# A change to a kernel

A Trainium2 kernel in raw Bass. Each change is traced through the code before it is run; then its result is given, and at the end why.

## The inputs

From the reference program:

~~~python
kernel_name = 'mk_gnn_ffn_d2_gnn_r8_d41df2'
~~~

The reference program's inputs, by name, type and shape:

~~~text
x: float32 [6250, 256]
src: int32 [100000]
dst: int32 [100000]
edge_weight: float32 [100000]
L0_gnn_W0: float32 [256, 256]
L0_gnn_as0: float32 [4, 64]
L0_gnn_ad0: float32 [4, 64]
L0_gnn_b0: float32 [256]
L0_gnn_W1: float32 [256, 256]
L0_gnn_as1: float32 [4, 64]
L0_gnn_ad1: float32 [4, 64]
L0_gnn_b1: float32 [256]
L0_gnn_W2: float32 [256, 256]
L0_gnn_as2: float32 [4, 64]
L0_gnn_ad2: float32 [4, 64]
L0_gnn_b2: float32 [256]
L0_ffn_Wr: float32 [256, 8]
L0_ffn_W1s: float32 [256, 1024]
L0_ffn_b1s: float32 [1024]
L0_ffn_W2s: float32 [1024, 256]
L0_ffn_b2s: float32 [256]
L0_ffn_W1p: float32 [8, 256, 1024]
L0_ffn_b1p: float32 [8, 1024]
L0_ffn_W2p: float32 [8, 1024, 256]
L0_ffn_b2p: float32 [8, 256]
L1_gnn_W1: float32 [256, 256]
L1_gnn_b1: float32 [256]
L1_gnn_W2: float32 [256, 256]
L1_gnn_b2: float32 [256]
L1_ffn_sW1: float32 [256, 256]
L1_ffn_sb1: float32 [256]
L1_ffn_sW2: float32 [256, 128]
L1_ffn_sb2: float32 [128]
L1_ffn_sW3: float32 [128, 256]
L1_ffn_sb3: float32 [256]
L1_ffn_eW1: float32 [4, 256, 128]
L1_ffn_eb1: float32 [4, 128]
L1_ffn_eW2: float32 [4, 128, 64]
L1_ffn_eb2: float32 [4, 64]
L1_ffn_eW3: float32 [4, 64, 256]
L1_ffn_eb3: float32 [4, 256]
L1_ffn_gW: float32 [256, 4]
L1_ffn_gb: float32 [4]
~~~

## The kernel

This version passes the check below. Parts that the changes do not touch are left out, as marked.

~~~python
from contextlib import ExitStack
import numpy as np
import concourse.bass as bass
from concourse import mybir
F32 = mybir.dt.float32
I32 = mybir.dt.int32
U32 = mybir.dt.uint32
BF16 = mybir.dt.bfloat16
ALU = mybir.AluOpType
ACT = mybir.ActivationFunctionType
AX = mybir.AxisListType
P = 128
D = 256
NN = 6250
NE = 100000
NT = -(-NN // P)
NP = NT * P
EC = -(-NE // P)
EP = EC * P
H = 4
HD = D // H
# ... lines 22 to 24 left out
FAR = 1 << 22
TROWS = EC + 2
GMAX = 1024
GC = GMAX // P
W = 4
GP = 7
GB = W * GP
NG = -(-EC // GB)
# ... lines 33 to 43 left out
RW = D + H
AW = D + 2 * H
HB = H * GB
TB = NG * GB
UT = 7
NB = NT // UT
# ... lines 50 to 55 left out
SHG = -(-NP // GS)
MAXG = SHG + 2 * NP // GS + E0
FT0 = F0 // P
class Kit:
    def __init__(self, nc):
        self.nc, self.n = nc, 0
    def stage(self):
        return Stage(self)
class Stage(ExitStack):
    def __init__(self, kit):
        super().__init__()
        self.kit, self.sems = kit, []
    def sb(self, name, shape, dt=F32):
        self.kit.n += 1
        return self.enter_context(self.kit.nc.sbuf_tensor(f"{name}_{self.kit.n}", shape, dt))
    def ps(self, name, shape, dt=F32):
        self.kit.n += 1
        n = int(np.prod(shape[1:]))
        whole = self.enter_context(self.kit.nc.psum_tensor(f"{name}_{self.kit.n}", [P, -(-n // 512) * 512], dt))
        view = whole[0:shape[0], 0:n]
        if len(shape) == 2:
            return view
        names = "abcd"[:len(shape) - 1]
        return view.rearrange(f"p ({' '.join(names)}) -> p {' '.join(names)}", **dict(zip(names, shape[1:])))
    def sem(self, name):
        self.kit.n += 1
        if not self.sems:
            self.callback(self.zero_sems)
        s = self.kit.nc.alloc_semaphore(f"{name}_{self.kit.n}")
        self.sems.append(s)
        return s
    def pool_sem(self, name):
        self.kit.n += 1
        return self.kit.nc.alloc_semaphore(f"{name}_{self.kit.n}")
# ... lines 90 to 93 left out
            def _(pool):
                for s in self.sems:
                    pool.sem_clear(s)
        for s in self.sems:
            nc.release_semaphore(s)
class Chain:
    def __init__(self, eng, sem):
        self.eng, self.sem, self.n = eng, sem, 0
    def link(self, ins):
        self.n += 1
        ins.then_inc(self.sem, 1)
        self.eng.wait_ge(self.sem, self.n)
def ds(start, size=1):
    return bass.ds(start, size)
def constants(nc, kit, c):
    with kit.stage() as st:
# ... lines 110 to 113 left out
        with nc.Block() as block:
            @block.gpsimd
            def _(pool):
                nc.gpsimd.memset(c.ident[:, :], 0.0).then_inc(zeroed, 1)
                nc.gpsimd.memset(c.ones[:, :], 1.0).then_inc(made, 1)
                pool.wait_ge(zeroed, 1)
                nc.gpsimd.affine_select(out=c.ident[:, :], in_=c.ident[:, :], compare_op=ALU.not_equal,
                                        fill=1.0, base=0, pattern=[[-1, P]], channel_multiplier=1
                                        ).then_inc(made, 1)
                nc.gpsimd.iota(iota_i[:, :], pattern=[[1, P + 1]], base=0, channel_multiplier=0
                               ).then_inc(counted, 1)
            @block.vector
            def _(dve):
                dve.wait_ge(counted, 1)
                nc.vector.tensor_copy(c.iota[:, :], iota_i[:, :]).then_inc(made, 1)
def step_tables(nc, kit, c, a):
    with kit.stage() as st:
        sb, ps, sem = st.sb, st.ps, st.sem
        dst_i = sb("dst_i", [P, EC], I32)
        prev_i = sb("prev_i", [P, EC], I32)
        next_i = sb("next_i", [P, EC], I32)
# ... lines 135 to 141 stand in the diff
        grown = sb("grown", [P, NT])
        came = sb("came", [P, NT])
# ... lines 144 to 147 left out
        gnum_i = sb("gnum_i", [P, GC], I32)
        gnum = sb("gnum", [P, GC])
        le = sb("le", [P, NT])
        tn = sb("tn", [P, GC])
# ... lines 152 to 156 left out
        zsp = sb("zsp", [P, EC * 8])
        rows_i = sb("rows_i", [P, GC, P], I32)
        rows_d = sb("rows_d", [P, GC, P], I32)
        rows_w = sb("rows_w", [P, GC, P])
        rows_s = sb("rows_s", [P, GC, P])
# ... lines 162 to 167 stand in the diff
        numbered = sem("numbered")
        table = sem("table")
        filled = sem("filled")
        counted = sem("counted")
        summed = sem("summed")
        chosen = sem("chosen")
        fetched = st.pool_sem("fetched")
        lined = sem("lined")
        cleared = sem("cleared")
        laid = sem("laid")
# ... lines 178 to 184 stand in the diff
                sp.dma_start(dst_i[:, :], a["dst"][1:1 + EP].rearrange("(p j) -> p j", p=P)).then_inc(loaded, 16)
                sp.dma_start(prev_i[:, :], a["dst"][0:EP].rearrange("(p j) -> p j", p=P)).then_inc(loaded, 16)
# ... lines 187 to 192 stand in the diff
                    sp.dma_start(rows[:, 0:ROWC, :], of[0:full].rearrange("(k p q) -> p k q", p=P, q=P)
                                 ).then_inc(lined, 16)
# ... lines 195 to 201 stand in the diff
                for f in range(empty.shape[0]):
                    sp.dma_start(empty[f, :, :], zsp[:, 0:width]).then_inc(filled, 16)
                few = (SHG + 2 * NP // GS) * GS
                sp.dma_start(c.slots_out[few:, :].rearrange("(p r) d -> p (r d)", p=P),
                             zsp[:, 0:((MAXG + 1) * GS - few) // P * D]).then_inc(filled, 16)
                sp.wait_ge(filled, (empty.shape[0] + 2) * 16)
            @block.gpsimd
# ... lines 209 to 216 stand in the diff
            @block.vector
            def _(dve):
                ch = Chain(dve, dve_own)
# ... lines 220 to 226 stand in the diff
                ch.link(v.tensor_tensor(c.goes_on[:, :], dst_f[:, :], oth_f[:, :], ALU.is_equal))
                ch.link(v.tensor_scalar(c.pen_fwd[:, :], c.goes_on[:, :], 1.0, BIG, ALU.subtract, ALU.mult))
                ch.link(v.tensor_copy(oth_f[:, :], next_i[:, :]))
                ch.link(v.tensor_tensor(junk[:, :], dst_f[:, :], oth_f[:, :], ALU.is_equal))
                ch.link(v.tensor_scalar(c.pen_bwd[:, :], junk[:, :], 1.0, BIG, ALU.subtract, ALU.mult))
# ... lines 232 to 246 stand in the diff
                ch.link(v.tensor_scalar(gs[:, :], gs[:, :], float(W), None, ALU.mult))
                for k in range(GC):
                    ch.link(v.tensor_scalar(le[:, :], gs[:, :], gnum[:, k:k + 1], None, ALU.is_le, ALU.add,
                                            accum_out=tn[:, k:k + 1]))
# ... lines 251 to 277 left out
                ch.link(v.tensor_scalar(le[:, 0:NT - 1], pair_f[:, 1:NT], un[:, 3:4], None, ALU.is_lt, ALU.add,
                                        accum_out=cols[:, 0:1]))
# ... lines 280 to 282 left out
                ch.link(v.tensor_scalar(le[:, 0:NT - 1], pair_f[:, 1:NT], un[:, 3:4], None, ALU.is_lt, ALU.add,
                                        accum_out=cols[:, 2:3]))
# ... lines 285 to 287 left out
                v.nop().then_inc(unit_col, 1)
                dve.wait_ge(unit_row, 1)
                ch.link(v.tensor_copy(c.steps[:, :], pcol[0:1, P:3 * P]))
# ... lines 291 to 298 stand in the diff
                dve.wait_ge(fetched, GC * 16)
                ch.link(v.tensor_copy(rows_r[:, :, :], rows_d[:, :, :]))
                for k in range(GC):
                    ins = v.tensor_scalar(rows_r[:, k, :], rows_r[:, k, :], tmp[:, k:k + 1], None, ALU.subtract)
                ch.link(ins)
                v.nop().then_inc(laid, 1)
                for b in range(GC // 4):
                    dve.wait_ge(turned, b + 1)
                    for j, to in enumerate((c.idx, c.drel, c.ew)):
                        n = min(to.shape[1] - b * 4 * P, 4 * P)
# ... lines 309 to 318 stand in the diff
                                     start=True, stop=True)
                for j in range(3):
                    ins = nc.tensor.matmul(punit[:, j, :], cols[:, j:j + 1], c.ident[:, :], start=True, stop=True)
                ins.then_inc(unit_row, 1)
                pe.wait_ge(laid, 1)
                for b in range(GC // 4):
                    if b:
                        pe.wait_ge(kept, b)
                    for m, rows in enumerate((rows_s, rows_r, rows_w)):
# ... lines 328 to 413 stand in the diff
def norm_stage(nc, kit, c, a, X, add, outs, want):
    project, turn = want == "project", want != "rows"
    with kit.stage() as st:
        sb, ps, sem = st.sb, st.ps, st.sem
# ... lines 418 to 426 left out
        loaded = st.pool_sem("loaded")
        read = sem("read")
        own = sem("own")
        summed = sem("summed")
        normed = sem("normed")
        turned = sem("turned")
        kept = sem("kept")
        rowed = sem("rowed")
        stored = sem("stored")
        passed = [sem(f"passed{k}") for k in range(4)]
        if project:
# ... lines 438 to 440 left out
            prod = sem("prod")
            hkept = sem("hkept")
            spread = st.pool_sem("spread")
# ... lines 444 to 446 left out
        with nc.Block() as block:
# ... lines 448 to 467 left out
                def _(pool):
                    with pool.Fori(0, NB) as i:
                        pool.wait_ge(read, i + 1)
                        pool.sem_inc(passed[3], 1)
                        pool.dma_start(xin[:, ds((i & 1) * UT, UT), :], a["x"][ds(i * (UT * P), UT * P), :].rearrange(
                            "(k p) d -> p k d", p=P)).then_inc(loaded, 16)
                        pool.wait_ge(loaded, (i + 1) * 16)
                        pool.sem_inc(passed[3], 1)
            if want in ("rows", "both"):
                @block.sync
                def _(sp):
                    with sp.Fori(0, NB) as i:
                        if want == "rows":
                            sp.wait_ge(normed, (i + 1) * UT)
                        else:
                            sp.wait_ge(rowed, i + 2)
                        sp.dma_start(outs["rows"][ds(i * (UT * P), UT * P), :].rearrange("(k p) d -> p k d", p=P),
                                     outs["rows_sb"][:, ds(i * UT, UT), :]).then_inc(stored, 16)
                    sp.wait_ge(stored, 16 * NB)
# ... lines 487 to 499 left out
            def _(dve):
# ... lines 501 to 503 left out
                with dve.Fori(0, NB) as i:
                    o = i * 3
                    tiles = ds(i * UT, UT)
# ... lines 507 to 554 left out
            def _(act):
# ... lines 556 to 558 left out
                def part(i, steps):
                    for k in steps:
# ... lines 561 to 565 left out
                        if k < UT:
# ... lines 567 to 571 left out
                            nc.scalar.activation(to, pT[k % 2][:, :, :], ACT.Copy).then_inc(kept, 1)
                        if project and k:
                            m = k - 1
                            act.wait_ge(prod, i * UT + (m + 1 + UT))
# ... lines 576 to 578 left out
                            nc.scalar.activation(c.logit[:, ds(i * UT + m), :].rearrange("p o d -> p (o d)"),
                                                 pH[m % 2][:, D:D + 2 * H], ACT.Copy).then_inc(hkept, 1)
# ... lines 581 to 593 left out
            if turn:
                @block.tensor
                def _(pe):
                    pe.sem_inc(turned, UT)
                    if project:
                        pe.sem_inc(prod, UT)
                    with pe.Fori(0, NB) as i:
                        for k in range(UT + project):
                            if k < UT:
# ... lines 603 to 608 left out
                                ins.then_inc(turned, 1)
                            if project and k:
# ... lines 611 to 614 left out
                                for h in range(2):
# ... lines 616 to 678 stand in the diff
        none = sb("none", [H, TB * P - EP])
        cut = sb("cut", [1, 2, NG, 1])
        least = sb("least", [HB, 2, NG])
        turned = sb("turned", [NG, 2, HB])
# ... lines 683 to 688 stand in the diff
                for k, pen in enumerate((c.pen_fwd, c.pen_bwd)):
# ... lines 690 to 692 left out
                sp.dma_start(c.d_rows[:, EP:TB * P], none[:, :]).then_inc(loaded, 16)
                sp.wait_ge(stored, 48)
                for k in range(2):
                    at = c.pens[k:k + 1, :].rearrange("o (m e) -> o m e", m=NG)
                    last = k * (GB * P - 1)
# ... lines 698 to 700 left out
                for h in range(H):
                    for k in range(2):
                        sp.dma_start(c.penT[h * GB:(h + 1) * GB, k, :, :],
                                     c.pens[k, :].rearrange("(m b q) -> b m q", b=GB, q=P)).then_inc(loaded, 16)
                sp.wait_ge(kept, 1)
# ... lines 706 to 727 stand in the diff
        sb, ps, sem = st.sb, st.ps, st.sem
# ... lines 729 to 740 left out
        both, gone = sb("both", [P, 2, 2 * H]), sb("gone", [P, 2, H])
# ... lines 742 to 747 left out
        pw = ps("pw", [P, 2, H, GB])
        scale = ps("scale", [P, 2, H])
        landed = [[st.pool_sem(f"landed{h}_{k}") for k in range(2)] for h in range(2)]
        index_put = sem("index_put")
        picked = sem("picked")
        turned, ended, rowed, rkept, carried = sem("turned"), sem("ended"), sem("rowed"), sem("rkept"), sem("carried")
        lowered, exped, firsts, paid = sem("lowered"), sem("exped"), sem("firsts"), sem("paid")
        link = sem("link")
# ... lines 756 to 761 left out
        own = free[:, 0:EC * H].rearrange("p (j h) -> p j h", h=H)
        node = free[:, OWN * AW:OWN * AW + EC * H].rearrange("p (h j) -> p h j", h=H)
# ... lines 764 to 766 left out
        weighed, cleared, summed, kept = sem("weighed"), sem("cleared"), sem("summed"), sem("kept")
        differed, scaled = sem("differed"), sem("scaled")
        passed = [sem(f"passed{k}") for k in range(4)]
# ... lines 770 to 1034 left out
        sb, ps, sem = st.sb, st.ps, st.sem
# ... lines 1036 to 1040 left out
        wps = ps("wps", [P, 2, GB])
# ... lines 1042 to 1050 left out
        summed = sem("summed")
        kept = sem("kept")
        passed = [sem(f"passed{k}") for k in range(4)]
# ... lines 1054 to 1178 left out
        sb, ps, sem = st.sb, st.ps, st.sem
# ... lines 1180 to 1188 left out
        loaded = [sem(f"loaded{i}") for i in range(NB)]
        stored = [sem(f"stored{k}") for k in range(UT)]
        own, fin_made, turned = sem("own"), sem("fin_made"), sem("turned")
        differed, exped = sem("differed"), sem("exped")
        kept, prod, hkept = sem("kept"), sem("prod"), sem("hkept")
        spread = st.pool_sem("spread")
        passed = [sem(f"passed{k}") for k in range(4)]
# ... lines 1196 to 1200 left out
                def _(pool):
                    for t in range(NT):
                        pool.wait_ge(hkept, t + 1 + UT)
                        first_terms(pool, c, t).then_inc(spread, 16)
                    pool.wait_ge(spread, 16 * NT)
# ... lines 1206 to 1252 left out
                def _(sp):
                    for i in range(NB):
                        sp.dma_start(own_row[:, i * UT:(i + 1) * UT, :], table[i * (UT * P):(i + 1) * (UT * P), 0:D]
                                     .rearrange("(k p) d -> p k d", p=P)).then_inc(loaded[i], 16)
                    for i in range(NB):
                        sp.wait_ge(loaded[i], 16)
                @block.scalar
                def _(act):
                    act.wait_ge(differed, 1)
                    nc.scalar.activation(part[:, :, :, :], gone[:, :, :, :], ACT.Exp).then_inc(exped, 1)
# ... lines 1263 to 1323 left out
        sb, ps, sem = st.sb, st.ps, st.sem
# ... lines 1325 to 1328 left out
        junk = sb("junk", [P, D])
        squares = sb("squares", [P, D])
        fin_made, turned, kept = sem("fin_made"), sem("turned"), sem("kept")
        prod, hkept, made, squared = sem("prod"), sem("hkept"), sem("made"), sem("squared")
# ... lines 1333 to 1335 left out
            def _(sp):
                for i in range(NB):
                    sp.dma_start(outs["sbuf"][:, i * UT:(i + 1) * UT, :],
                                 table[i * UT * P:(i + 1) * UT * P, :].rearrange("(k p) d -> p k d", p=P)
                                 ).then_inc(emb_in, 16)
                    sp.wait_ge(emb_in, (i + 1) * 16)
# ... lines 1342 to 1405 left out
        sb, ps, sem = st.sb, st.ps, st.sem
        lt = sb("lt", [E, UT * P])
# ... lines 1408 to 1416 left out
        prod, kept, turned, put, own = sem("prod"), sem("kept"), sem("turned"), sem("put"), sem("own")
        asked, given, passed = sem("asked"), sem("given"), sem("passed")
# ... lines 1419 to 1491 left out
            def _(act):
                act.wait_ge(asked, 1)
                nc.scalar.activation(ex[:, :, :], ex[:, :, :], ACT.Exp).then_inc(given, 1)
                act.wait_ge(asked, 2)
                nc.scalar.activation(dd[:, :, :], dd[:, :, :], ACT.Exp).then_inc(given, 1)
                if gbias is not None:
                    act.wait_ge(asked, 3)
                    nc.scalar.activation(w2[:, :, :], w2[:, :, :], ACT.Exp).then_inc(given, 1)
def assign_slots(nc, kit, c, pick, slot_i, group_i):
    with kit.stage() as st:
        sb, ps, sem = st.sb, st.ps, st.sem
        row_i, row = sb("row_i", [P, 1], I32), sb("row", [P, 1])
        before = sb("before", [P, P])
        one = sb("one", [P, NT])
        hit = [sb(f"hit{j}", [P, NT, E0]) for j in range(2)]
        both = sb("both", [P, NT, E0])
# ... lines 1508 to 1516 left out
        numbered, own, ready, summed = sem("numbered"), sem("own"), sem("ready"), sem("summed")
        with nc.Block() as block:
            @block.gpsimd
            def _(pool):
                nc.gpsimd.iota(row_i[:, :], pattern=[[0, 1]], base=0, channel_multiplier=1).then_inc(numbered, 1)
            @block.tensor
            def _(pe):
                pe.wait_ge(ready, 1)
                nc.tensor.matmul(pre[:, :], before[:, :], tot[:, :], start=True, stop=True)
                nc.tensor.matmul(cnt[:, :], c.ones[:, :], tot[:, :], start=True, stop=True).then_inc(summed, 1)
# ... lines 1527 to 1563 left out
        sb, ps, sem = st.sb, st.ps, st.sem
# ... lines 1565 to 1574 left out
        w_loaded = [st.pool_sem(f"w_loaded{b}") for b in range(2)]
        put = st.pool_sem("put")
        got = sem("got")
        turned = sem("turned")
# ... lines 1579 to 1584 left out
        done = sem("done")
        passed = [sem(f"passed{k}") for k in range(5)]
# ... lines 1587 to 1617 left out
                def load(g):
                    sp.wait_ge(turned, g + 1)
                    sp.dma_start(xg[:, :, :], slots_in[ds(g * GS, GS), :].rearrange("(k p) d -> p k d", p=P)
                                 ).then_inc(got, 16)
# ... lines 1622 to 1714 left out
def combine(nc, kit, c, slot_i, w1, w2, slots_out, X, emb, table):
    R = 4
    with kit.stage() as st:
        sb, sem = st.sb, st.sem
# ... lines 1719 to 1723 left out
        loaded = [sem(f"loaded{k}") for k in range(R)]
        got = [st.pool_sem(f"got{k}") for k in range(R)]
        own, added, varied, rooted = sem("own"), sem("added"), sem("varied"), sem("rooted")
# ... lines 1727 to 1729 left out
            def _(sp):
                for t in range(NT):
                    if t >= R:
                        sp.wait_ge(added, t - R + 1)
                    sp.dma_start(shared[:, t % R, :], slots_out[t * P:(t + 1) * P, :]).then_inc(loaded[t % R], 16)
            @block.gpsimd
            def _(pool):
                for t in range(NT):
                    if t >= R:
                        pool.wait_ge(added, t - R + 1)
                    for j in range(2):
                        pool.indirect_dma_start(routed[:, t % R, j, :], None, slots_out,
                                                bass.IndirectOffsetOnAxis(ap=slot_i[:, t, j:j + 1], axis=0)
                                                ).then_inc(got[t % R], 16)
            @block.scalar
            def _(act):
                for i in range(NB):
                    act.wait_ge(varied, i + 2)
                    nc.scalar.activation(std[:, :], mv[:, :, 1], ACT.Sqrt, bias=eps[:, :]).then_inc(rooted, 1)
                    act.wait_ge(normed, (i + 1) * UT)
                    act.dma_start(table[i * UT * P:(i + 1) * UT * P, :].rearrange("(k p) d -> p k d", p=P),
                                  emb[:, i * UT:(i + 1) * UT, :]).then_inc(stored, 16)
                act.wait_ge(stored, 16 * NB)
# ... lines 1753 to 1784 left out
        sb, ps, sem = st.sb, st.ps, st.sem
# ... lines 1786 to 1795 left out
        loaded, up, bent, down, tmp_made, added, stored = (sem(x) for x in (
            "loaded", "up", "bent", "down", "tmpm", "added", "stored"))
# ... lines 1798 to 1905 left out
def loads(nc, kit, pairs):
    with kit.stage() as st:
        loaded = st.sem("loaded")
        with nc.Block() as block:
            @block.sync
            def _(sp):
                for to, fr in pairs:
                    sp.dma_start(to, fr).then_inc(loaded, 16)
                sp.wait_ge(loaded, 16 * len(pairs))
def program(nc, a, out):
    kit = Kit(nc)
# ... lines 1917 to 1919 left out
    c.t_dst = dram("t_dst", [TROWS, P], I32)
# ... lines 1921 to 1926 left out
    table = [dram(f"table{k}", [NP, RW]) for k in range(2)]
    emb = dram("emb", [NP, D])
    with kit.stage() as whole:
        c.ident, c.ones = whole.sb("ident", [P, P]), whole.sb("ones", [P, P])
        c.iota = whole.sb("iota", [P, P + 1])
        c.idx = whole.sb("idx", [P, IDXC], I32)
        c.ew = whole.sb("ew", [P, NG * GB])
        c.drel = whole.sb("drel", [P, GMAX])
# ... lines 1935 to 1938 left out
        with kit.stage() as gat:
            c.far_i = gat.sb("far_i", [P, P], I32)
            c.first_edge = gat.sb("first_edge", [P, NT], I32)
            c.goes_on = gat.sb("goes_on", [P, EC])
            c.pen_fwd = gat.sb("pen_fwd", [P, EC])
            c.pen_bwd = gat.sb("pen_bwd", [P, EC])
            c.edge_pen = gat.sb("edge_pen", [P, 3])
# ... lines 1946 to 1957 stand in the diff
                attention_pass(nc, kit, c, table[layer % 2], accs)
                c.wp, c.gbias = c.wps[min(layer + 1, 2)], c.gbiases[layer]
                outs = ({"rows": table[(layer + 1) % 2]} if layer < 2
# ... lines 1961 to 2003 left out
def add_into(nc, kit, to, ap):
    with kit.stage() as st:
        done = st.sem("done")
        with nc.Block() as block:
            @block.vector
            def _(dve):
                nc.vector.tensor_tensor(to, to, ap, ALU.add).then_inc(done, 1)
def inverse_norms(nc, kit, s):
    with kit.stage() as st:
        rooted, own = st.sem("rooted"), st.sem("own")
        with nc.Block() as block:
            @block.scalar
            def _(act):
                nc.scalar.activation(s[:, :], s[:, :], ACT.Sqrt).then_inc(rooted, 1)
            @block.vector
            def _(dve):
                dve.wait_ge(rooted, 1)
                nc.vector.tensor_scalar(s[:, :], s[:, :], 1e-12, None, ALU.max).then_inc(own, 1)
                dve.wait_ge(own, 1)
                nc.vector.reciprocal(s[:, :], s[:, :]).then_inc(own, 1)
# ... lines 2024 to 2052 left out
~~~

## The check

Each version is built for the chip and then run in the instruction-level simulator with its race detector on. The run must end, and the outputs must be finite and agree with the reference within bounds. A version can fail by a data race, a semaphore race, a deadlock, NaN or inf, wrong values, a read of memory that it has not written, or a refusal by the build. The simulator fills memory that was never written with NaN and refuses most reads of bytes that still belong to an earlier tile. The race detector takes semaphore waits and drains, with what follows from them, as order. Queue order serves between TensorE's matmuls and transposes, except in the row-tile case below; on another engine it does not order a compute instruction's write after an earlier compute instruction's read, whatever the distance. It also counts as data races, when nothing orders them, two engines on one PSUM bank and 32-partition quadrant, reads included; two matmuls from different row tiles of one tiling mode into one bank and quadrant; and two Pool instructions in which different Q7 cores both read or both write the same 16 partitions, the cores being counted from each operand's start partition. A wait on an engine's compute instruction covers its earlier compute instructions. Most reads of SBUF or PSUM bytes last written under another tensor's name are refused, padding included.

## Change 1, to the kernel above

~~~diff
--- before.py
+++ after.py
@@ -135,7 +135,12 @@
         dst_f = sb("dst_f", [P, EC])
         oth_f = sb("oth_f", [P, EC])
         junk = sb("junk", [P, EC])
-        below = sb("below", [P, NT + 1])
+        last_i, last_f = sb("last_i", [1, EC], I32), sb("last_f", [1, EC])
+        edge_at, sought = sb("edge_at", [P, 1]), sb("sought", [P, 2])
+        sought_i, found_i = sb("sought_i", [P, 1], I32), sb("found_i", [P, P], I32)
+        found_f = sb("found_f", [P, P])
+        parts = sb("parts", [P, 2, NT + 1])
+        plast = ps("plast", [P, 2, 512])
         bound_i = sb("bound_i", [P, NT + 1], I32)
         pair_i = sb("pair_i", [P, NT + 1], I32)
         pair_f = sb("pair_f", [P, NT + 1])
@@ -162,6 +167,7 @@
         rows_r = sb("rows_r", [P, GC, P])
         psum = ps("psum", [P, 3, 4, P])
         pcol = ps("pcol", [P, 512])
+        pbound = ps("pbound", [P, 2, NT + 1])
         punit = ps("punit", [1, 3, P])
         loaded = sem("loaded")
         dve_own = sem("dve_own")
@@ -178,7 +184,9 @@
         turned = sem("turned")
         kept = sem("kept")
         unit_col, unit_row = sem("unit_col"), sem("unit_row")
-        sel = sb("sel", [P, GC, NT])
+        ends_in, ends_f, ends_put, ends_kept = sem("ends_in"), sem("ends_f"), sem("ends_put"), sem("ends_kept")
+        asked = sem("asked")
+        answered = st.pool_sem("answered")
         with nc.Block() as block:
             @block.sync
             def _(sp):
@@ -187,6 +195,10 @@
                 sp.dma_start(next_i[:, :], a["dst"][2:2 + EP].rearrange("(p j) -> p j", p=P)).then_inc(loaded, 16)
                 e = a["dst"][1:1 + EP].rearrange("(t q) -> t q", q=P)
                 sp.dma_start(c.t_dst[0:EC, :], e).then_inc(table, 16)
+                sp.dma_start(last_i[:, :], e[:, P - 1:P].rearrange("t o -> o t"), allow_slow_non_contiguous=True
+                             ).then_inc(ends_in, 16)
+                sp.wait_ge(numbered, 2)
+                sp.dma_start(c.t_dst[EC:TROWS, :], c.far_i[0:TROWS - EC, :]).then_inc(table, 16)
                 sp.wait_ge(cleared, 2)
                 full, tail = ROWC * P * P, ROWR * P
                 for rows, of in ((rows_i, a["src"]), (rows_w, a["edge_weight"])):
@@ -195,7 +207,6 @@
                     sp.dma_start(rows[0:ROWR, ROWC, :], of[full:full + tail].rearrange("(p q) -> p q", q=P)
                                  ).then_inc(lined, 16)
                 sp.wait_ge(numbered, 3)
-                sp.dma_start(c.t_dst[EC:TROWS, :], c.far_i[0:TROWS - EC, :]).then_inc(table, 16)
                 sp.dma_start(c.spread.rearrange("(p j) c -> p (j c)", p=P), zsp[:, 0:EC * H]).then_inc(filled, 16)
                 width = FILL * D
                 empty = c.slots_in[NP:(MAXG + 1) * GS, :].rearrange("(f p r) d -> f p (r d)", p=P, r=FILL)
@@ -209,8 +220,12 @@
             def _(pool):
                 nc.gpsimd.iota(gnum_i[:, :], pattern=[[P, GC]], base=0, channel_multiplier=1).then_inc(numbered, 1)
                 nc.gpsimd.iota(c.far_i[:, :], pattern=[[0, P]], base=FAR, channel_multiplier=0).then_inc(numbered, 1)
+                nc.gpsimd.memset(zsp[:, :], 0.0).then_inc(numbered, 1)
+                pool.wait_ge(asked, 1)
+                pool.wait_ge(table, 2 * 16)
+                pool.indirect_dma_start(found_i[:, :], None, c.t_dst,
+                                        bass.IndirectOffsetOnAxis(ap=sought_i[:, 0:1], axis=0)).then_inc(answered, 16)
                 pool.wait_ge(chosen, 1)
-                pool.wait_ge(table, 2 * 16)
                 for k in range(GC):
                     at = bass.IndirectOffsetOnAxis(ap=te_i[:, k:k + 1], axis=0)
                     pool.indirect_dma_start(rows_d[:, k, :], None, c.t_dst, at).then_inc(fetched, 16)
@@ -220,7 +235,17 @@
                 v = nc.vector
                 v.memset(rows_i[:, ROWC:GC, :], 0.0).then_inc(cleared, 1)
                 v.memset(rows_w[:, ROWC:GC, :], 0.0).then_inc(cleared, 1)
-                v.memset(zsp[:, :], 0.0).then_inc(numbered, 1)
+                dve.wait_ge(ends_in, 16)
+                v.tensor_copy(last_f[:, :], last_i[:, :]).then_inc(ends_f, 1)
+                dve.wait_ge(numbered, 2)
+                ch.link(v.tensor_copy(gnum[:, :], gnum_i[:, :]))
+                ch.link(v.tensor_scalar(edge_at[:, :], gnum[:, 0:1], float(P), None, ALU.mult))
+                v.tensor_scalar(c.node[:, :], c.iota[:, 0:NT], float(P), gnum[:, 0:1], ALU.mult, ALU.add)
+                v.tensor_scalar(c.to_next[:, :], c.iota[:, 1:P + 1], gnum[:, 0:1], None, ALU.is_equal)
+                dve.wait_ge(ends_kept, 2)
+                ch.link(v.tensor_scalar(junk[:, :], c.last[:, :], edge_at[:, :], None, ALU.is_lt, ALU.add,
+                                        accum_out=sought[:, 0:1]))
+                v.tensor_copy(sought_i[:, :], sought[:, 0:1]).then_inc(asked, 1)
                 dve.wait_ge(loaded, 48)
                 ch.link(v.tensor_copy(dst_f[:, :], dst_i[:, :]))
                 ch.link(v.tensor_copy(oth_f[:, :], prev_i[:, :]))
@@ -232,15 +257,19 @@
                 ch.link(v.tensor_reduce(c.edge_pen[:, 0:1], c.goes_on[:, :], AX.X, ALU.min))
                 ch.link(v.tensor_reduce(c.edge_pen[:, 1:2], c.pen_fwd[:, :], AX.X, ALU.min))
                 ch.link(v.tensor_reduce(c.edge_pen[:, 2:3], c.pen_bwd[:, :], AX.X, ALU.min))
-                for n in range(NT + 1):
-                    ch.link(v.tensor_scalar(junk[:, :], dst_f[:, :], float(P * n), None, ALU.is_lt, ALU.add,
-                                            accum_out=below[:, n:n + 1]))
+                dve.wait_ge(answered, 16)
+                ch.link(v.tensor_copy(found_f[:, :], found_i[:, :]))
+                ch.link(v.tensor_scalar(found_f[:, :], found_f[:, :], edge_at[:, :], None, ALU.is_lt, ALU.add,
+                                        accum_out=sought[:, 1:2]))
+                for k in range(2):
+                    ch.link(v.tensor_scalar(parts[:, k, :], c.ident[:, 0:NT + 1], sought[:, k:k + 1], None, ALU.mult))
                 v.nop().then_inc(counted, 1)
-                dve.wait_ge(numbered, 3)
-                ch.link(v.tensor_copy(gnum[:, :], gnum_i[:, :]))
                 ch.link(v.tensor_scalar(group_at[:, :], c.iota[:, 1:NG + 1], float(GP), None, ALU.mult))
                 dve.wait_ge(summed, 1)
-                ch.link(v.tensor_copy(bound_i[:, :], pcol[:, 0:NT + 1]))
+                ch.link(v.tensor_copy(c.bound[:, :, :], pbound[:, :, :]))
+                ch.link(v.scalar_tensor_tensor(out=pair_f[:, :], in0=c.bound[:, 0, :], scalar=float(P),
+                                               in1=c.bound[:, 1, :], op0=ALU.mult, op1=ALU.add))
+                ch.link(v.tensor_copy(bound_i[:, :], pair_f[:, :]))
                 ch.link(v.tensor_scalar(pair_i[:, :], bound_i[:, :], 9, None, ALU.arith_shift_right))
                 ch.link(v.tensor_copy(pair_f[:, :], pair_i[:, :]))
                 ch.link(v.tensor_tensor(gs[:, :], pair_f[:, 0:NT], c.iota[:, 0:NT], ALU.add))
@@ -291,8 +320,6 @@
                 ch.link(v.tensor_copy(c.units[:, 0:3, :], punit[:, :, :]))
                 ch.link(v.memset(c.units[:, 3, 0:1], 0))
                 ch.link(v.tensor_copy(c.units[:, 3, 1:P], c.units[:, 0, 0:P - 1]))
-                for k in range(GC):
-                    v.tensor_scalar(sel[:, k, :], c.iota[:, 0:NT], tn[:, k:k + 1], None, ALU.is_equal)
                 ch.link(v.tensor_scalar(tmp[:, :], tn[:, :], float(P), None, ALU.mult))
                 dve.wait_ge(lined, 4 * 16)
                 ch.link(v.tensor_copy(rows_s[:, :, :], rows_i[:, :, :]))
@@ -309,10 +336,21 @@
                         ins = v.tensor_copy(to[:, b * 4 * P:b * 4 * P + n],
                                             psum[:, j, :, :].rearrange("p a b -> p (a b)")[:, 0:n])
                     ins.then_inc(kept, 1)
+            @block.scalar
+            def _(act):
+                act.wait_ge(ends_put, 1)
+                for j in range(2):
+                    nc.scalar.activation(c.last[:, j * (EC // 2):(j + 1) * (EC // 2)], plast[:, j, 0:EC // 2], ACT.Copy
+                                         ).then_inc(ends_kept, 1)
             @block.tensor
             def _(pe):
+                pe.wait_ge(ends_f, 1)
+                for j in range(2):
+                    ins = nc.tensor.matmul(plast[:, j, 0:EC // 2], c.ones[0:1, :],
+                                           last_f[:, j * (EC // 2):(j + 1) * (EC // 2)], start=True, stop=True)
+                ins.then_inc(ends_put, 1)
                 pe.wait_ge(counted, 1)
-                nc.tensor.matmul(pcol[:, 0:NT + 1], c.ones[:, :], below[:, :], start=True, stop=True).then_inc(summed, 1)
+                nc.tensor.matmul(pbound[:, :, :], c.ones[:, :], parts[:, :, :], start=True, stop=True).then_inc(summed, 1)
                 pe.wait_ge(unit_col, 1)
                 for k in range(2):
                     nc.tensor.matmul(pcol[0:1, (k + 1) * P:(k + 2) * P], cols[:, 3 + k:4 + k], c.ident[:, :],
@@ -328,86 +366,6 @@
                         for k in range(4):
                             ins = nc.tensor.transpose(psum[:, m, k, :], rows[:, 4 * b + k, :], c.ident[:, :])
                     ins.then_inc(turned, 1)
-        step_cols = st.sb("step_cols", [P, GMAX])
-        lt = [st.sb(f"lt{b}", [P, 8, P], BF16) for b in range(2)]
-        ones_h = st.sb("ones_h", [P, 1], BF16)
-        iota_h = st.sb("iota_h", [P, 1, P], BF16)
-        drel_h = st.sb("drel_h", [P, GMAX, 1], BF16)
-        inside = st.sb("inside", [P, GMAX], BF16)
-        tcol = st.sb("tcol", [P, P + 1])
-        at_f = st.sb("at_f", [P, 2, NT])
-        pcnt = [st.ps(f"pcnt{b}", [P, 8]) for b in range(2)]
-        pfirst = psum[:, 0:2, 0, 0:NT]
-        pt = st.ps("pt", [P, P + 1])
-        setup, compared, colsum = st.sem("setup"), st.sem("compared"), st.sem("colsum")
-        moved, own2, tposed = st.sem("moved"), st.sem("own2"), st.sem("tposed")
-        tkept, found = st.sem("tkept"), st.sem("found")
-        passed = [st.sem(f"passed{j}") for j in range(3)]
-        NGB = GMAX // 8
-        with nc.Block() as block:
-            @block.vector
-            def _(dve):
-                v = nc.vector
-                ch = Chain(dve, own2)
-                v.memset(ones_h[:, :], 1.0)
-                v.tensor_copy(drel_h[:, :, 0], c.drel[:, :])
-                v.tensor_scalar(inside[:, :], c.drel[:, :], float(P), None, ALU.is_lt).then_inc(setup, 1)
-                ch.link(v.tensor_copy(iota_h[:, 0, :], c.iota[:, 0:P]))
-                dve.wait_ge(setup, 1)
-                with dve.Fori(0, NGB // 2) as i:
-                    for b in range(2):
-                        dve.wait_ge(colsum, i * 2 + (b + 1))
-                        dve.sem_inc(passed[0], 1)
-                        v.tensor_tensor(lt[b][:, :, :], iota_h[:, :, :].to_broadcast([P, 8, P]),
-                                        drel_h[:, ds(i * 16 + b * 8, 8), :].to_broadcast([P, 8, P]), ALU.is_gt
-                                        ).then_inc(compared, 1)
-                for k in range(GC):
-                    dve.wait_ge(tposed, k + 1)
-                    if k:
-                        dve.wait_ge(found, k)
-                    v.tensor_copy(tcol[:, :], pt[:, :]).then_inc(tkept, 1)
-                dve.wait_ge(found, GC)
-                ch.link(v.tensor_copy(at_f[:, :, :], pfirst[:, :, :]))
-                ch.link(v.tensor_tensor(at_f[:, 1, :], at_f[:, 1, :], at_f[:, 0, :], ALU.is_equal))
-                ch.link(v.tensor_scalar(at_f[:, 1, :], at_f[:, 1, :], float(FAR), None, ALU.mult))
-                ch.link(v.tensor_scalar(pair_f[:, 0:NT], pair_f[:, 0:NT], float(W * P), None, ALU.mult))
-                ch.link(v.tensor_tensor(at_f[:, 0, :], at_f[:, 0, :], pair_f[:, 0:NT], ALU.add))
-                ch.link(v.tensor_tensor(at_f[:, 0, :], at_f[:, 0, :], at_f[:, 1, :], ALU.add))
-                ch.link(v.tensor_copy(c.first_edge[:, :], at_f[:, 0, :]))
-            @block.scalar
-            def _(act):
-                act.sem_inc(moved, 2)
-                with act.Fori(0, NGB // 2) as i:
-                    for b in range(2):
-                        act.wait_ge(colsum, i * 2 + (b + 3))
-                        act.sem_inc(passed[1], 1)
-                        nc.scalar.activation(step_cols[:, ds(i * 16 + b * 8, 8)], pcnt[b][:, :], ACT.Copy
-                                             ).then_inc(moved, 1)
-            @block.tensor
-            def _(pe):
-                pe.wait_ge(setup, 1)
-                pe.sem_inc(colsum, 2)
-                with pe.Fori(0, NGB // 2) as i:
-                    for b in range(2):
-                        pe.wait_ge(compared, i * 2 + (b + 1))
-                        pe.wait_ge(moved, i * 2 + (b + 1))
-                        pe.sem_inc(passed[2], 1)
-                        for k in range(8):
-                            ins = nc.tensor.matmul(pcnt[b][:, k:k + 1], lt[b][:, k, :], ones_h[:, :],
-                                                   start=True, stop=True)
-                        ins.then_inc(colsum, 1)
-                pe.wait_ge(moved, NGB + 2)
-                for k in range(GC):
-                    if k:
-                        pe.wait_ge(tkept, k)
-                    nc.tensor.transpose(pt[:, 0:P], step_cols[:, k * P:(k + 1) * P], c.ident[:, :])
-                    nc.tensor.matmul(pt[:, P:P + 1], inside[:, k * P:(k + 1) * P], ones_h[:, :],
-                                     start=True, stop=True).then_inc(tposed, 1)
-                    pe.wait_ge(tkept, k + 1)
-                    for m in range(2):
-                        ins = nc.tensor.matmul(pfirst[:, m, :], tcol[:, m:m + P], sel[:, k, :],
-                                               start=(k == 0), stop=(k == GC - 1), skip_group_check=True)
-                    ins.then_inc(found, 1)
 def first_terms(pool, c, t):
     return pool.indirect_dma_start(c.spread, bass.IndirectOffsetOnAxis(ap=c.first_edge[:, t:t + 1], axis=0),
                                    c.logit[:, t, H:2 * H], None, bounds_check=EP - 1, oob_is_err=False)
@@ -616,63 +574,8 @@
                                     ins = nc.tensor.matmul(pH[m % 2][:, :], xt[:, m, h, :], c.wp[:, h, :],
                                                            start=(h == 0), stop=(h == 1))
                                 ins.then_inc(prod, 1)
-def attention_weights(nc, kit, c, a):
+def block_tables(nc, kit, c, a):
     L = len(c.wps)
-    with kit.stage() as st:
-        sb, ps, sem = st.sb, st.ps, st.sem
-        avec = sb("avec", [P, L, 2, 2 * H])
-        wt = [sb(f"wt{l}", [P, 2, D]) for l in range(L)]
-        pw = [ps(f"pw{l}", [P, 2, 2, P]) for l in range(L)]
-        pa = [ps(f"pa{l}", [P, 2, 2 * H]) for l in range(L)]
-        loaded = [sem(f"loaded{l}") for l in range(L)]
-        clear, turned, kept, prod, done = sem("clear"), sem("turned"), sem("kept"), sem("prod"), sem("done")
-        with nc.Block() as block:
-            def load(eng, l):
-                eng.dma_start(c.wps[l][:, :, 0:D], a[f"L0_gnn_W{l}"].rearrange("(k p) n -> p k n", p=P)
-                              ).then_inc(loaded[l], 16)
-                eng.dma_start(c.gbiases[l][:, :], a[f"L0_gnn_b{l}"].rearrange("(a n) -> a n", a=1)
-                              .to_broadcast([P, D])).then_inc(loaded[l], 16)
-                eng.wait_ge(clear, 1)
-                for j, s in enumerate((a[f"L0_gnn_as{l}"], a[f"L0_gnn_ad{l}"])):
-                    for h in range(H):
-                        r = h * HD % P
-                        eng.dma_start(avec[r:r + HD, l, h * HD // P, j * H + h:j * H + h + 1],
-                                      s[h, :].rearrange("(n a) -> n a", a=1)).then_inc(loaded[l], 16)
-            @block.sync
-            def _(sp):
-                for l in range(0, L, 2):
-                    load(sp, l)
-            @block.scalar
-            def _(act):
-                for l in range(1, L, 2):
-                    load(act, l)
-            @block.vector
-            def _(dve):
-                nc.vector.memset(avec[:, :, :, :], 0.0).then_inc(clear, 1)
-                for l in range(L):
-                    dve.wait_ge(turned, l + 1)
-                    nc.vector.tensor_copy(wt[l][:, :, :].rearrange("p a (b n) -> p a b n", b=2), pw[l][:, :, :, :]
-                                          ).then_inc(kept, 1)
-                for l in range(L):
-                    dve.wait_ge(prod, l + 1)
-                    nc.vector.tensor_copy(c.wps[l][:, :, D:D + 2 * H], pa[l][:, :, :]).then_inc(done, 1)
-            @block.tensor
-            def _(pe):
-                for l in range(L):
-                    pe.wait_ge(loaded[l], (2 + 2 * H) * 16)
-                    for j in range(2):
-                        for k in range(2):
-                            ins = nc.tensor.transpose(pw[l][:, j, k, :], c.wps[l][:, k, j * P:(j + 1) * P],
-                                                      c.ident[:, :])
-                    ins.then_inc(turned, 1)
-                for l in range(L):
-                    pe.wait_ge(kept, l + 1)
-                    for k in range(2):
-                        for j in range(2):
-                            ins = nc.tensor.matmul(pa[l][:, k, :], wt[l][:, j, k * P:(k + 1) * P], avec[:, l, j, :],
-                                                   start=(j == 0), stop=(j == 1))
-                    ins.then_inc(prod, 1)
-def block_tables(nc, kit, c):
     with kit.stage() as st:
         sb, ps, sem = st.sb, st.ps, st.sem
         far = sb("far", [2, TB * P - EP])
@@ -683,6 +586,23 @@
         pt = ps("pt", [NG, 2, HB])
         filled, stored, cuts, loaded = sem("filled"), sem("stored"), sem("cuts"), sem("loaded")
         reduced, put, kept, bounced = sem("reduced"), sem("put"), sem("kept"), sem("bounced")
+        avec = sb("avec", [P, L, 2, 2 * H])
+        wt = [sb(f"wt{l}", [P, 2, D]) for l in range(L)]
+        pw = [ps(f"pw{l}", [P, 2, 2, P]) for l in range(L)]
+        pa = ps("pa", [P, L, 2, 2 * H])
+        w_loaded = [sem(f"w_loaded{l}") for l in range(L)]
+        clear, w_turned, w_kept, prod, done = sem("clear"), sem("w_turned"), sem("w_kept"), sem("prod"), sem("done")
+        lower = sb("lower", [P, EC])
+        place = sb("place", [P, 2, NT])
+        block_i = sb("block_i", [P, NT], I32)
+        found_i, found_f = sb("found_i", [P, NT, P], I32), sb("found_f", [P, UT, P])
+        smaller = sb("smaller", [P, P])
+        lastrow = sb("lastrow", [1, P])
+        pnext = ps("pnext", [P, 2, NT])
+        alike = sb("alike", [P, 2, NT])
+        first_f = sb("first_f", [P, NT])
+        own, asked, placed, shifted = sem("own"), sem("asked"), sem("placed"), sem("shifted")
+        answered = [st.pool_sem(f"answered{i}") for i in range(NB)]
         with nc.Block() as block:
             @block.sync
             def _(sp):
@@ -706,22 +626,102 @@
                 for k in range(2):
                     sp.dma_start(c.pass_d[:, k, :], turned[:, k, :]).then_inc(bounced, 16)
                 sp.wait_ge(bounced, 32)
+            @block.scalar
+            def _(act):
+                act.wait_ge(clear, 1)
+                for l in range(L):
+                    act.dma_start(c.wps[l][:, :, 0:D], a[f"L0_gnn_W{l}"].rearrange("(k p) n -> p k n", p=P)
+                                  ).then_inc(w_loaded[l], 16)
+                    act.dma_start(c.gbiases[l][:, :], a[f"L0_gnn_b{l}"].rearrange("(a n) -> a n", a=1)
+                                  .to_broadcast([P, D])).then_inc(w_loaded[l], 16)
+                    for j, s in enumerate((a[f"L0_gnn_as{l}"], a[f"L0_gnn_ad{l}"])):
+                        for h in range(H):
+                            r = h * HD % P
+                            act.dma_start(avec[r:r + HD, l, h * HD // P, j * H + h:j * H + h + 1],
+                                          s[h, :].rearrange("(n a) -> n a", a=1)).then_inc(w_loaded[l], 16)
+            @block.gpsimd
+            def _(pool):
+                for i in range(NB):
+                    pool.wait_ge(asked, i + 1)
+                    for t in range(i * UT, (i + 1) * UT):
+                        pool.indirect_dma_start(found_i[:, t, :], None, c.t_dst,
+                                                bass.IndirectOffsetOnAxis(ap=block_i[:, t:t + 1], axis=0)
+                                                ).then_inc(answered[i], 16)
             @block.vector
             def _(dve):
                 v = nc.vector
+                ch = Chain(dve, own)
                 v.memset(far[:, :], -BIG).then_inc(filled, 1)
                 v.memset(none[:, :], 0.0).then_inc(filled, 1)
                 v.memset(cut[:, :, :, :], -BIG).then_inc(filled, 1)
+                v.memset(avec[:, :, :, :], 0.0).then_inc(clear, 1)
+                v.tensor_scalar(lastrow[:, :], c.iota[0:1, 0:P], float(P - 1), None, ALU.is_equal)
+                def search(i):
+                    tiles = slice(i * UT, (i + 1) * UT)
+                    for t in range(i * UT, (i + 1) * UT):
+                        ch.link(v.tensor_scalar(lower[:, :], c.last[:, :], c.node[:, t:t + 1], None, ALU.is_lt, ALU.add,
+                                                accum_out=place[:, 0, t:t + 1]))
+                    v.tensor_copy(block_i[:, tiles], place[:, 0, tiles]).then_inc(asked, 1)
+                def count(i):
+                    dve.wait_ge(answered[i], UT * 16)
+                    ch.link(v.tensor_copy(found_f[:, :, :], found_i[:, i * UT:(i + 1) * UT, :]))
+                    for k in range(UT):
+                        t = i * UT + k
+                        ch.link(v.tensor_scalar(smaller[:, :], found_f[:, k, :], c.node[:, t:t + 1], None, ALU.is_lt,
+                                                ALU.add, accum_out=place[:, 1, t:t + 1]))
+                for i in range(NB):
+                    search(i)
+                    if i == 3:
+                        for l in range(L):
+                            dve.wait_ge(w_turned, l + 1)
+                            v.tensor_copy(wt[l][:, :, :].rearrange("p a (b n) -> p a b n", b=2), pw[l][:, :, :, :]
+                                          ).then_inc(w_kept, 1)
+                    if i == 5:
+                        dve.wait_ge(prod, L)
+                        for l in range(L):
+                            v.tensor_copy(c.wps[l][:, :, D:D + 2 * H], pa[:, l, :, :]).then_inc(done, 1)
+                    if i:
+                        count(i - 1)
                 dve.wait_ge(loaded, 16 * (2 * H + 1))
                 v.tensor_reduce(least[:, :, :], c.penT[:, :, :, :], AX.X, ALU.min).then_inc(reduced, 1)
+                count(NB - 1)
+                v.nop().then_inc(placed, 1)
+                ch.link(v.scalar_tensor_tensor(out=first_f[:, :], in0=place[:, 0, :], scalar=float(P),
+                                               in1=place[:, 1, :], op0=ALU.mult, op1=ALU.add))
                 dve.wait_ge(put, 1)
                 v.tensor_copy(turned[:, :, :], pt[:, :, :]).then_inc(kept, 1)
+                dve.wait_ge(shifted, 1)
+                ch.link(v.tensor_tensor(alike[:, :, :], pnext[:, :, :], place[:, :, :], ALU.is_equal))
+                ch.link(v.tensor_tensor(alike[:, 0, :], alike[:, 0, :], alike[:, 1, :], ALU.mult))
+                ch.link(v.scalar_tensor_tensor(out=first_f[:, :], in0=alike[:, 0, :], scalar=float(FAR),
+                                               in1=first_f[:, :], op0=ALU.mult, op1=ALU.add))
+                ch.link(v.tensor_copy(c.first_edge[:, :], first_f[:, :]))
             @block.tensor
             def _(pe):
+                for l in range(L):
+                    pe.wait_ge(w_loaded[l], (2 + 2 * H) * 16)
+                    for j in range(2):
+                        for k in range(2):
+                            ins = nc.tensor.transpose(pw[l][:, j, k, :], c.wps[l][:, k, j * P:(j + 1) * P],
+                                                      c.ident[:, :])
+                    ins.then_inc(w_turned, 1)
+                for l in range(L):
+                    pe.wait_ge(w_kept, l + 1)
+                    for k in range(2):
+                        for j in range(2):
+                            ins = nc.tensor.matmul(pa[:, l, k, :], wt[l][:, j, k * P:(k + 1) * P], avec[:, l, j, :],
+                                                   start=(j == 0), stop=(j == 1))
+                    ins.then_inc(prod, 1)
                 pe.wait_ge(reduced, 1)
                 for k in range(2):
                     ins = nc.tensor.transpose(pt[:, k, :], least[:, k, :], c.ident[0:HB, 0:HB])
                 ins.then_inc(put, 1)
+                pe.wait_ge(placed, 1)
+                for k in range(2):
+                    nc.tensor.matmul(pnext[:, k, :], c.to_next[:, :], place[:, k, :], start=True, stop=False)
+                    ins = nc.tensor.matmul(pnext[:, k, :], lastrow[:, :], c.bound[0:1, k, 1:NT + 1],
+                                           start=False, stop=True)
+                ins.then_inc(shifted, 1)
 def attention_pass(nc, kit, c, table, accs):
     OWN = -(-EC * H // AW)
     with kit.stage() as st:
@@ -1946,12 +1946,15 @@
             c.wps = [gat.sb(f"wp{l}", [P, 2, D + 2 * H]) for l in range(3)]
             c.gbiases = [gat.sb(f"gbias{l}", [P, D]) for l in range(3)]
             c.logit = gat.sb("logit", [P, NT, 2 * H])
+            c.last = gat.sb("last", [P, EC])
+            c.node = gat.sb("node", [P, NT])
+            c.to_next = gat.sb("to_next", [P, P])
+            c.bound = gat.sb("bound", [P, 2, NT + 1])
             constants(nc, kit, c)
             step_tables(nc, kit, c, a)
             c.penT = gat.sb("penT", [HB, 2, NG, P])
             c.dT = gat.sb("dT", [HB, NG, P])
-            block_tables(nc, kit, c)
-            attention_weights(nc, kit, c, a)
+            block_tables(nc, kit, c, a)
             c.wp = c.wps[0]
             norm_stage(nc, kit, c, a, None, "input", {"rows": table[0]}, "project")
             for layer in range(3):
~~~

### Trace

1. Hunks in order.
- `step_tables` buffers: `below` and `sel` go. New are `last_i/f`, `edge_at`, `sought`, `sought_i`, `found_i/f`, `parts`, PSUM `plast` [P,2,512] and `pbound` [P,2,50], and semaphores `ends_*`, `asked`, `answered`.
- SP: new `last_i` load; the `far_i` store moves up behind `numbered >= 2`.
- Pool: takes over the `zsp` memset; new gather into `found_i`.
- DVE: new search for tile bounds; writes `c.node`, `c.to_next`, `c.bound`.
- ACT and PE: `plast` to `c.last`; matmul into `pbound`.
- The second block of `step_tables` is removed.
- `attention_weights` merges into `block_tables`, with a new search that writes `c.first_edge`; PSUM `pa` and `pnext`.
- `program`: four new `gat` tensors.

2. Constants. NT = 49, EC = 782, EC//2 = 391, NB = 7, GC = 8, GB = 28, NG = 28, HB = 112, TROWS = 784.

3. PSUM in `step_tables`. `ps` rounds each tensor up to 512 fp32. `plast` takes 2 banks, `psum` 3, `pcol` 1, `pbound` 1 and `punit` 1, which makes 8 and fits exactly. Each `plast[:, j, 0:391]` lies in its own bank. `pbound` has 100 columns.

4. PSUM in `block_tables`. L = 3. `pt` has 224 columns (1 bank), `pw` takes 3 banks, `pa` has 48 columns (1 bank) and `pnext` 98 columns (1 bank). The total is 6 banks.

5. `numbered`. All three increments now come from Pool: `gnum_i`, `far_i`, `zsp`. The waits are on 2 (SP for `far_i`, DVE for `gnum_i`) and 3 (SP for `zsp`). A wait on an engine's compute instruction covers its earlier compute instructions, so each value names a single instruction. The three instructions write different tensors with the same core split.

6. `table`. There are two DMAs and one wait, `pool.wait_ge(table, 2 * 16)`, which is the full count. It precedes both the new gather and the later ones. Is there a cycle? Pool increments `numbered` before waiting on `asked`. SP reaches the `far_i` store before `cleared`. DVE gets `ends_in`, then PE and ACT run, then `ends_kept` arrives and `asked` follows. No cycle forms.

7. `last_i` DMA. It moves 782 single-element runs, far under 65,535 descriptors, and carries `allow_slow_non_contiguous=True`. `last_f` is ordered by `ends_in`, the PE read by `ends_f`, the ACT read by `ends_put` on the last matmul, and the DVE read by `ends_kept >= 2`.

8. New DVE neighbours in `step_tables`. `gnum` and `edge_at` are linked. `c.node` and `c.to_next` read the linked `gnum`. They are unlinked themselves, but the following link covers them. `sought_i` follows the linked accumulation. The later `junk` write comes after a link. The gather index counts rows whose last `dst` is below 128p, at most 782, which is inside 784 rows. The in-place compare on `found_f` overlaps exactly. `parts` is linked before `v.nop().then_inc(counted, 1)`, so the nop follows a real wait. `pbound` is read after `summed`. The value 128·row + count is the number of sorted edges below 128n, the same quantity `below` summed.

9. Removed block. Its waits and semaphores leave with it. `c.first_edge` is now written in `block_tables`, before `norm_stage` uses it through `first_terms`. The last DVE copies in the first block increment `kept`, and the final value is not waited on. The next block is separated by the block boundary, and those lines are left out.

10. `lastrow`. The line is `v.tensor_scalar(lastrow[:, :], c.iota[0:1, 0:P], float(P - 1), None, ALU.is_equal)`, unlinked. The first link in `search(0)` covers it. PE reads it after `placed`, whose nop follows the last link of `count(6)`.

11. `search(i)`. Seven linked accumulations write `place[:, 0, t]`, then the copy writes `block_i[:, tiles]` with `asked` = i+1. Pool waits for i+1 and reads only those columns. The copy is unlinked and reads `place[:, 0, tiles]`. The next instruction writes `lower` and `place[:, 0, t+1]`, different bytes. Indices are at most 782, so they are in range.

12. `count(i)`. It waits for `answered[i] >= 112`, the full count of seven DMAs on a per-batch semaphore. The rewrite of `found_f` follows linked reads, so write-after-read is closed by the links. `smaller` and `lower` are rewritten only after links.

13. Weights. ACT issues 2 + 8 = 10 DMAs per layer after `clear`, and PE waits for 160. The `wt[l]` copies wait for `w_turned >= l+1`, and each `pw[l]` has its own bank. Does the shared `pa` bank conflict? DVE waits for `prod >= L` before any read, so all PE writes are done. The groups (l,k) run one after another, each with start at j=0 and stop at j=1. A later start clears bits, not data. The copy into `c.wps[l][:, :, D:D+2H]` touches columns disjoint from the DMA and the transposes.

14. Deadlock in `block_tables`. At i=3 DVE needs `w_turned`, which depends on `clear`, already issued. At i=5 it needs `prod`, which depends on `w_kept`. `reduced` comes before `placed`, the same order in which PE waits. DVE then waits for `put` and `shifted`, both reachable. Every wait can be met.

15. `pt`. PE writes it and DVE reads it after `put`, while PE writes `pnext` in another bank. DVE reads `place` for `first_f` while PE reads it too, which is two SBUF reads.

16. `pnext` matmuls. Each k issues a K=128 matmul with start, then a K=1 matmul from partition 0 that accumulates onto the same columns. Is this a row-tile conflict? The rule covers different row tiles of one tiling mode. The K=128 matmul uses the full array. Both K=1 matmuls start at row 0, so they share one row tile. Queue order therefore serves. The k=1 start clears bits only after group 0 has closed. DVE reads after `shifted`, which is attached to the last matmul, with one PSUM input.

17. Values. `to_next[q, m] = (m+1 == q)`, so `pnext[m] = place[m+1]` for m < 127 and 0 for m = 127. `lastrow` adds `c.bound[0, k, t+1]`, the (row, count) pair for node 128(t+1). That pair comes from the same two-level search, so the pairs compare like for like. Equal pairs mean a node with no edges, and adding FAR pushes it past `bounds_check=EP - 1`. All magnitudes stay below 2^24. `first_f` is the global first edge of the node, matching the removed sum. The padding of `a["dst"]` is prepared in lines left out.

18. SBUF. `gat` grows by 3128 + 196 + 512 + 400 = 4236 bytes per partition for all attention stages. `block_tables` adds about 25 KB for `found_i` plus about 15 KB of other buffers, and `step_tables` loses `sel` and the second block's buffers. The totals of later stages are left out, so no sum can be formed.

19. Weighing. No printed line shows a race, an unmet wait or an unwritten read. The riskiest new access is the mixed K=128 and K=1 accumulation into `pnext` and its DVE read. It is closed by the shared row origin and by `dve.wait_ge(shifted, 1)`. Next come the shared `pa` bank, closed by `dve.wait_ge(prod, L)`, and the 4236 bytes of lasting SBUF growth, which could draw a build refusal. The forecast is a pass.

Verdict before the run: it passes the check (chance of passing: 66 in 100).

### Result

The version passed the check. It also gave the right result on a Trainium2 chip.

## Why change 1 passed

A near version failed with a data race:

~~~text
PsumBankConflict: PSUM bank conflict (core 0): DVE READ(pa_119) and the earlier PE WRITE(pa_119) both use PSUM bank 4, partitions 0-31, and nothing orders them: the earlier instruction is PE instruction #56 and engine DVE is only synchronized with PE instructions through #48.
Prior Instruction I-923 :  PE Matmult out=[dt.float32@pa_119_set+40:[[512, 128], [1, 8]]] in=[dt.float32@avec_112_set+40:[[48, 128], [1, 8]], dt.float32@wt2_115_set+384:[[512, 128], [1, 128]]] start_tensor_calc=False stop_tensor_calc=True tile_size=(128, 128) tile_position=(0, 0)  update:S[prod_126]++1
[cut]
~~~

From that version to this one:

~~~diff
--- before.py
+++ after.py
@@ -678,6 +678,6 @@
                                           ).then_inc(w_kept, 1)
                     if i == 5:
+                        dve.wait_ge(prod, L)
                         for l in range(L):
-                            dve.wait_ge(prod, l + 1)
                             v.tensor_copy(c.wps[l][:, :, D:D + 2 * H], pa[:, l, :, :]).then_inc(done, 1)
                     if i:
~~~

The place most likely to break is `pa`. The old code gave each layer its own PSUM tensor `pa[l]`, padded by `ps` to a whole bank, so `dve.wait_ge(prod, l + 1)` was enough. The change packs all layers into `pa = ps("pa", [P, L, 2, 2 * H])`, which is 3·2·8 = 48 columns in one bank.

The deciding rule is in the check and in the Trainium skill, "PSUM — Partial Sum Buffer": two engines on one bank and quadrant collide even at disjoint columns. The page and the message agree. `dve.wait_ge(prod, L)` holds all three DVE copies until the last matmul into `pa` has completed.

The near version kept the per-layer wait. Its message names a DVE read of `pa_119` against PE write I-923 in bank 4. Output offset 40 = 2·16 + 8 is l = 2, k = 1, and `wt2` offset 384 = 256 + 128 gives j = 1. That is the last matmul, the one that raises `prod` to 3. DVE was synchronized only through #48, eight instructions before #56, which matches two layers of four matmuls. The read is likely the layer 0 copy after `prod >= 1`. The near version on a chip: not run.

The trace in hindsight. Step 13 decided it: it asked about the shared `pa` bank and closed it with `dve.wait_ge(prod, L)`. Step 19 ranked `pnext` above `pa`; the near version failed at `pa`.

Step 11 is false in "The next instruction writes `lower` and `place[:, 0, t+1]`". That holds only for i = 0. For i = 1, 2, 4, 6 the next instruction is the `found_f` copy of `count(i - 1)`, for i = 3 the `wt` copy, for i = 5 the `pa` copy. None writes `place[:, 0, :]`, so the closure stands.

Steps 9, 17 and 18 rested on left-out lines: the block boundary, the `dst` padding, the SBUF totals. The pass and the chip run settle them for these inputs.

To carry over. When per-iteration PSUM tensors are merged into one tensor that fits a single bank, and their matmuls write the same quadrant, check that the reader waits for the last matmul into that bank and quadrant, or that the later matmuls into it wait for the read; a wait only for the matmul that wrote its own columns is not enough.
